# A change to a kernel

A Trainium2 kernel in raw Bass. Each change is traced through the code before it is run; then its result is given, and at the end why.

## The inputs

The reference program's inputs, by name, type and shape:

~~~text
L0_attn_a_x: float32 [2, 1024, 128]
L0_attn_a_Wq_w: float32 [128, 128]
L0_attn_a_Wq_b: float32 [128]
L0_attn_a_Wk_w: float32 [128, 128]
L0_attn_a_Wk_b: float32 [128]
L0_attn_a_Wv_w: float32 [128, 128]
L0_attn_a_Wv_b: float32 [128]
L0_attn_a_Wo_w: float32 [128, 128]
L0_attn_a_Wo_b: float32 [128]
L0_attn_b_norm_weight: float32 [128]
L0_attn_b_w_q: float32 [128, 128]
L0_attn_b_w_k: float32 [128, 128]
L0_attn_b_w_v: float32 [128, 128]
L0_attn_b_w_f: float32 [128, 128]
L0_attn_b_gnorm_weight: float32 [128]
L0_attn_b_w_o: float32 [128, 128]
L0_ffn_Wqkv: float32 [6, 128, 3072]
L0_ffn_q_scale: float32 [6, 64]
L0_ffn_k_scale: float32 [6, 64]
L0_ffn_Wo: float32 [6, 1024, 128]
L0_ffn_ln_g: float32 [6, 128]
L0_ffn_ln_b: float32 [6, 128]
L0_ffn_W1: float32 [6, 128, 682]
L0_ffn_b1: float32 [6, 682]
L0_ffn_W2: float32 [6, 341, 128]
L0_ffn_b2: float32 [6, 128]
~~~

## The kernel

This version passes the check below. Parts that the changes do not touch are left out, as marked.

~~~python
from contextlib import ExitStack
import concourse.bass as bass
from concourse import mybir
F32 = mybir.dt.float32
BF16 = mybir.dt.bfloat16
F32R = mybir.dt.float32r
ALU = mybir.AluOpType
ACT = mybir.ActivationFunctionType
AX = mybir.AxisListType
P = 128
B, T, D = 2, 1024, 128
N = B * T
CH = 512
# ... lines 14 to 17 left out
DEPTH, HEADS, DH, WIN = 6, 16, 64, 32
INNER = HEADS * DH
PAIRS = HEADS // 2
BLK = 64
NB = CH // BLK
KEYS = BLK + WIN
QK_SCALE = 8.0
FI = int(D * 4 * 2 / 3)
FT = -(-FI // P)
# ... lines 27 to 39 left out
SS_SCALE = 2.0 ** 16
SS_EPS = 1e-24 * SS_SCALE
SS_BACK = 8 * 0.6931471805599453
ONE = 1
def pipelined(eng, per, count, lag, slot, peel_last=False):
    def run(it, first=False, end=False):
        for j in range(lag if end else per):
            def unit(k, j=j):
                back, jj = divmod(j - k, per)
                if (first and back < 0) or (end and back >= 0):
                    return None
                return it + back, jj
# ... lines 52 to 59 left out
def hybrid_kernel(nc, w, c, out):
# ... lines 61 to 66 left out
    with ctx:
        ps = ctx.enter_context(nc.psum_tensor("ps", [P, 8 * CH], F32))
        bank = [ps[:, k * CH:(k + 1) * CH] for k in range(8)]
        wide = [ps[:, 4 * CH:6 * CH], ps[:, 6 * CH:8 * CH]]
# ... lines 71 to 93 left out
        def ln_act(act, n, after=None):
# ... lines 95 to 123 left out
        ss_eps = sb("ss_eps", [P, 1])
# ... lines 125 to 151 left out
        S = stack_semaphores(sem)
# ... lines 153 to 183 left out
def stage_a(nc, w, c, sem, bank, wide, xT, y, ident, identb, ln_pe, ln_act, ln_dve, cs, ln_call, cen, sqr, rstd,
# ... lines 185 to 195 left out
    def step_at(x):
        m, i = divmod(x, STEPS)
        c_, j = (0, i) if i < 4 else (1, i - 4)
        q0 = max(P * j, CH * c_)
        return m, c_, j, q0, CH * (c_ + 1)
    def is_diag(x):
        _, c_, j, _, _ = step_at(x)
# ... lines 203 to 232 left out
    with ExitStack() as st:
# ... lines 234 to 237 left out
        bias = sb("a_bias", [P, 4])
# ... lines 239 to 244 left out
        pT = sb("a_pT", [P, 3, 4, CH])
# ... lines 246 to 251 left out
        oT = sb("a_oT", [P, T])
# ... lines 253 to 264 left out
        st_mm, exp_done, mask_done, pv_mm, oz_cp = (sem("a_st_mm"), sem("a_exp_done"), sem("a_mask_done"),
# ... lines 266 to 280 left out
        with nc.Block() as block:
# ... lines 282 to 303 left out
            def _(pe):
# ... lines 305 to 333 left out
                def turned_scores(x, e):
                    m, c_, j, q0, q1 = step_at(x)
# ... lines 336 to 344 left out
                def values(x):
                    m, c_, j, q0, q1 = step_at(x)
                    b, qd = divmod(m, 4)
                    if j == 0:
                        pe.wait_ge(oz_cp, 2 * m + c_)
                    if is_diag(x):
                        pe.wait_ge(mask_done, diags_before(x) + 1)
                    else:
                        pe.wait_ge(exp_done, 4 * x + 4)
                    for e in range(4):
                        t = pe.matmul(bank[3][32 * e:32 * e + 32, q0 - CH * c_:CH], vz[:, QB * b + j, 4 * qd + e, :],
                                      pT[:, x % 3, e, 0:q1 - q0], start=(j == 0), stop=(q1 - q0 == P),
                                      skip_group_check=True)
                    t.then_inc(pv_mm, 1)
# ... lines 359 to 417 left out
            def _(act):
# ... lines 419 to 452 left out
                for x in range(LAST):
                    m, c_, j, q0, q1 = step_at(x)
# ... lines 455 to 543 left out
def stack(rep, ln_call, S, nc, w, c, bank, wide, xT, y, ident, identb, jmean, ln_eps, ss_eps, ss_back,
          ln_pe, ln_act, ln_dve, norm_done, cs, cen, sqr):
    with ExitStack() as st:
        def sb(name, shape, dt=F32):
            return st.enter_context(nc.sbuf_tensor(f"b{rep}_{name}", shape, dt))
        PAD = BLK
# ... lines 550 to 552 left out
        head_of = sb("head_of", [P, 32])
        take = sb("take", [P, 4, P], F32R)
        minus_hi = sb("minus_hi", [P, 1])
# ... lines 556 to 558 left out
        lng = sb("lng", [P, 2])
# ... lines 560 to 563 left out
        sq = sb("sq", [P, 4, CH])
        rn = sb("rn", [P, CH])
        rhi = sb("rhi", [P, CH], F32R)
        rsp = sb("rsp", [P, CH], F32R)
        prc = sb("prc", [P, 4, 2, CH])
        prs = sb("prs", [P, 2, 2, CH])
        sws = sb("sws", [P, 2, 2, CH])
        kr = sb("kr", [P, PAD + T])
        va = sb("va", [P, 2, 2, 1 + 2 * CH // P, P])
        vs = sb("vs", [P, 2, 2, 2 * CH // P, P])
        prob = sb("prob", [P, 4, NB, P])
        nmx = sb("nmx", [P, 2, NB])
        ssm = sb("ssm", [P, 2, NB])
        rinv = sb("rinv", [P, 2, NB])
        pT = sb("pT", [P, 2, 4, P])
        oT = sb("oT", [P, 2, CH])
        hid = sb("hid", [P, FT, CH])
        fin, gel = cen[:, 0, :], cen[:, 1:1 + FT, :]
        fsq, frs = sqr[:, 2, :], sqr[:, 3, :]
        L0 = DEPTH * rep
        FIRST = 2
        PER = 2 * 2 * PAIRS
        HALF = PER // 2
        FLAG = HALF + 3
        FSTEPS = 6
        LAG = 5
        ZERO = 8
        def um(u):
            return PER * (L0 + u[0]) + u[1], u[1] % 4
        def twos(u):
            return PER // 2 * (L0 + u[0]) + u[1] // 2
# ... lines 595 to 604 left out
        def ffn(u):
            if u is None or ending(u) or u[1] % HALF >= 2 * FSTEPS:
                return None, None, None
            which, step = divmod(u[1] % HALF, FSTEPS)
            k = 2 * (u[1] // HALF) + which
            return step, k, NC * (L0 + u[0]) + k
        def ffn_out(u):
            if u is None or ending(u) or u[1] % HALF not in (FSTEPS, 2 * FSTEPS):
                return None, None
            k = 2 * (u[1] // HALF) + u[1] % HALF // FSTEPS - 1
            return k, NC * (L0 + u[0]) + k
        UALL, CEND = PER * (L0 + DEPTH), NC * (L0 + DEPTH - 1) + 2
        more = prc[:, :, :, :].rearrange("p a b c -> p (a b) c")
        end_fin, end_fsq, end_frs = (fin, sqr[:, 0, :]), (fsq, sqr[:, 1, :]), (frs, sq[:, 0, :])
        end_gel, end_hid = (gel, sq[:, 1:1 + FT, :]), (hid[:, :, :], more[:, 0:FT, :])
# ... lines 620 to 623 left out
        def shifted(k):
            lo = k * CH + (k * CH % T == 0)
            return ((xs[0:BLK, cs(k)], y[0:BLK, cs(k)]),
                    (xs[BLK:P, lo:(k + 1) * CH], y[BLK:P, lo - 1:(k + 1) * CH - 1]))
        with nc.Block() as block:
            @block.sync
            def _(sp):
# ... lines 631 to 638 left out
                for dst, src in ((rot[:, :, :], c["rot"]), (band[:, :, :], c["band"]), (head_of[:, :], c["head_of"]),
                                 (prs[:, 0, 0, :].rearrange("p (s f) -> p s f", s=4), c["take"]),
                                 (minus_hi[:, :], c["minus_hi"])):
                    sp.dma_start(dst, src).then_inc(S["const_ld"], 16)
                for i, nm in enumerate(("L0_ffn_q_scale", "L0_ffn_k_scale")):
                    for h in range(2):
                        sp.dma_start(qks[h * DH:(h + 1) * DH, i, :], w[nm].rearrange("l p -> p l"), allow_slow_non_contiguous=True).then_inc(S["ld"], 16)
                sp.wait_ge(S["wqkv_ld"], ONE + 16 * (PAIRS * L0 + FIRST))
# ... lines 647 to 650 left out
                def slot(j, unit, sp=sp):
                    a, b, e = unit(0), unit(1), unit(5)
                    if e and closes(e) and not ending(e):
                        C = NC * (L0 + e[0]) + chunk(e)
                        sp.wait_ge(S["y_add"], ONE + um(e)[0] + 1)
                        sp.wait_ge(S["fin_done"], ONE + 32 * C)
                        for to, frm in shifted(chunk(e)):
                            sp.dma_start(to, frm).then_inc(S["fin_done"], 16)
                    if b:
                        U, r = um(b)
                        if r % 2:
                            g, at = group(b)[0], 4 * (r // 2)
                            sp.wait_ge(S["va_cp"], ONE + U + 1)
                            sp.wait_ge(S["vs_ld"], ONE + 16 * (U - 1))
                            sp.dma_start(vs[0:BLK, g, :, at:at + 4, :], va[BLK:P, g, :, at:at + 4, :]).then_inc(S["vs_ld"], 16)
                            sp.dma_start(vs[BLK:P, g, :, at:at + 4, :], va[0:BLK, g, :, at + 1:at + 5, :]).then_inc(S["vs_ld"], 16)
                        if b[1] > HALF and r == 3 and not (isinstance(b[0], int) and b[0] == DEPTH - 1):
                            sp.wait_ge(S["va_mm"], ONE + U + 1)
                            sp.wait_ge(S["wqkv_ld"], ONE + 16 * (PAIRS * (L0 + b[0] + 1) + pair(b) - 1))
                            load_qkv(b[0] + 1, pair(b) - 1)
                            load_qkv(b[0] + 1, pair(b))
                    if e:
                        U, r = um(e)
                        if e[1] > HALF and e[1] % 2 and not (isinstance(e[0], int) and e[0] == DEPTH - 1):
                            sp.wait_ge(S["wo_mm"], ONE + U + 1)
                            sp.wait_ge(S["wo_ld"], ONE + 16 * (PAIRS * (L0 + e[0] + 1) + pair(e)))
                            load_wo(e[0] + 1, pair(e))
                    if a and HALF <= j < HALF + 3:
# ... lines 679 to 683 left out
                        for dst, nm in ((lng[:, 0:1], "ln_g"), (lng[:, 1:2], "ln_b"), (b2[:, 0:1], "b2")):
# ... lines 685 to 692 left out
                        if j == HALF and not (isinstance(li, int) and li == 0):
                            sp.wait_ge(S["y_done"], ONE + NC * (L0 + li))
                        for dst, src in ffw[5 * (j - HALF):5 * (j - HALF) + 5]:
                            sp.dma_start(dst, src).then_inc(S["ffw_ld"], 16)
                    if a:
                        U, r = um(a)
                        sp.wait_ge(S["pk_done"], ONE + U + 1)
                        if b:
                            sp.wait_ge(S["add_done"], ONE + um(b)[0] + 1)
                        for h in range(4):
                            o = h ^ 1
                            sp.dma_start(sws[32 * o:32 * o + 32, r % 2, :, :], prs[32 * h:32 * h + 32, r % 2, :, :])\
                                .then_inc(S["swap_ld"], 16)
                    g = unit(FLAG)
                    ok, OC = ffn_out(g)
                    if ok is not None and not (isinstance(g[0], int) and g[0] == DEPTH - 1):
                        sp.wait_ge(S["y_done"], ONE + OC + 1)
                        sp.wait_ge(S["xin_done"], ONE + 16 * (2 * OC + 8))
                        for to, frm in shifted(ok):
                            sp.dma_start(to, frm).then_inc(S["xin_done"], 16)
                pipelined(sp, PER, DEPTH, LAG, slot, peel_last=True)
            @block.gpsimd
            def _(pool):
                if rep == 0:
                    for s in S.values():
                        pool.sem_inc(s, ONE)
                for t in (w1[:, :, :], w2[:, :, :], b1[:, :, :], kr[:, 0:PAD], va[:, :, :, 0, :], prob[:, :, :, 0:P - KEYS]):
                    pool.memset(t, 0.0).then_inc(S["zeroed"], 1)
                pool.wait_ge(S["zeroed"], ONE + ZERO * rep + 6)
                for b in range(B):
                    pool.memset(xs[BLK:P, b * T:b * T + 1], 0.0).then_inc(S["zeroed"], 1)
                def slot(j, unit, pool=pool):
                    v, u = unit(1), unit(3)
                    if u:
                        U, r = um(u)
                        pool.wait_ge(S["rinv_done"], ONE + U + 1)
                        pool.tensor_tensor(prob[:, r, :, P - KEYS:P], prob[:, r, :, P - KEYS:P],
                                           rinv[:, r % 2, :].rearrange("p (b a) -> p b a", a=1).broadcast_to([P, NB, KEYS]),
                                           ALU.mult).then_inc(S["pn_done"], 1)
                    if v:
                        U, r = um(v)
                        pool.wait_ge(S["swap_ld"], ONE + 64 * (U + 1))
                        pool.tensor_tensor(prc[:, r, :, :], prc[:, r, :, :], sws[:, r % 2, :, :], ALU.add)\
                            .then_inc(S["add_done"], 1)
                    step, k, C = ffn(unit(FLAG))
                    if step == 5:
                        pool.wait_ge(S["f_acp"], ONE + FT * C + FT)
                        pool.wait_ge(S["f_gelu"], ONE + C + 1)
                        pool.tensor_tensor(hid[:, :, :], hid[:, :, :], gel, ALU.mult).then_inc(S["f_hid"], 1)
                pipelined(pool, PER, DEPTH, LAG, slot)
            @block.tensor
            def _(pe):
# ... lines 745 to 747 left out
                def key_bank_free(u, pe=pe):
                    step, k, C = ffn(u)
                    if step == 0:
                        pe.wait_ge(S["f_cen"], ONE + C + 1)
                    elif step == 1:
                        pe.wait_ge(S["f_lnv"], ONE + C + 1)
                    elif step in (2, 3, 4):
                        pe.wait_ge(S["f_gcp"], ONE + FT * C + step - 1)
                def value_bank_free(u, pe=pe):
                    step, k, C = ffn(u)
                    ok, OC = ffn_out(u)
                    if step in (2, 3, 4):
# ... lines 760 to 776 stand in the diff
                    for o, e in ((0, 0), (1, 1), (1, 0), (0, 1)):
                        es = slice(e * DH, (e + 1) * DH)
                        pe.matmul(wide[0][o * BLK:(o + 1) * BLK, e * CH:e * CH + 4 * KEYS], identb[es, es],
                                  band[es, 1 if o or kb % 2 else 0, :], start=True, stop=False, skip_group_check=True)
                def values(d, h, pe=pe):
                    UD, kd = um(d)
                    g, pr, c2 = group(d)
                    pe.wait_ge(S["pt_cp"], ONE + 2 * UD + h + 1)
                    if h == 0:
                        pe.wait_ge(S["o_cp"], ONE + UD)
                        pe.wait_ge(S["vs_ld"], ONE + 64 * fours(d) + 32 * (kd % 2 + 1))
                    for m in range(2):
                        for o in range(2):
                            n = 2 * (2 * h + m) + o
                            v = va[:, g, pr, 1 + 4 * c2 + n // 2, :] if o else vs[:, g, pr, 4 * c2 + n // 2, :]
                            for e in range(2):
                                es = slice(e * DH, (e + 1) * DH)
                                t = pe.matmul(bank[7][es, n * BLK:(n + 1) * BLK], v[:, es],
# ... lines 795 to 812 stand in the diff
                        k = chunk(a)
                        W = wqkv[:, :, pair(a), :]
                        X = xs[:, cs(k)]
                        if isinstance(a[0], int) and a[0] == 0:
                            pe.wait_ge(S["wqkv_ld"], ONE + 16 * (PAIRS * L0 + (FIRST if j < 2 * FIRST else PAIRS)))
                        elif j < HALF and r == 0:
                            pe.wait_ge(S["wqkv_ld"], ONE + 16 * (PAIRS * (L0 + a[0]) + pair(a) + 2))
                        if j % HALF < 2:
                            pe.wait_ge(S["xin_done"], ONE + 16 * (8 * (L0 + a[0]) + 2 * (k + 1)))
                        pe.wait_ge(S["va_cp"], ONE + U)
# ... lines 823 to 868 stand in the diff
                        p0 = pair(a) - r // 2
                        for t in range(2):
                            at = (2 * (j // HALF) + r // 2) * CH + (2 * (r % 2) + t) * P
# ... lines 872 to 888 stand in the diff
                        pe.wait_ge(S["f_in"], ONE + C + 1)
                        if fk == 0:
                            pe.wait_ge(S["ffw_ld"], ONE + 208 * (L0 + f[0] + 1))
                        pe.matmul(bank[7], w1[:, 0, i * P:(i + 1) * P], fin, start=True, stop=True).then_inc(S["f_a"], 1)
                    if ok is not None:
                        pe.wait_ge(S["f_hid"], ONE + OC + 1)
                        for i in range(FT):
                            m = pe.matmul(bank[7], w2[:, i, :], hid[:, i, :], start=(i == 0), stop=(i == FT - 1))
                        m.then_inc(S["f_out"], 1)
                    if step in (0, 1, 2, 3, 4) and a:
                        pe.wait_ge(S["pk_done"], ONE + U + 1)
                    if step == 0:
                        pe.wait_ge(S["fin_done"], ONE + 32 * (C + 1))
                        pe.matmul(bank[1][:, :], jmean[:, :], xs[:, cs(fk)], start=True, stop=True).then_inc(S["f_mean"], 1)
                    elif step == 1:
                        pe.wait_ge(S["f_sq"], ONE + C + 1)
                        pe.matmul(bank[1][:, :], jmean[:, :], fsq, start=True, stop=True).then_inc(S["f_var"], 1)
                    elif step in (2, 3, 4):
                        pe.matmul(bank[1][:, :], w1[:, 1, i * P:(i + 1) * P], fin, start=True, stop=True).then_inc(S["f_g"], 1)
                pipelined(pe, PER, DEPTH, LAG, slot)
                pe.wait_ge(S["va_cp"], ONE + UALL)
                for n in range(2):
                    if n == 1:
                        pe.wait_ge(S["pk_done"], ONE + UALL)
# ... lines 913 to 915 left out
                pe.wait_ge(S["qn_done"], ONE + UALL)
                pe.wait_ge(S["exp_done"], ONE + UALL)
# ... lines 918 to 920 left out
                pe.wait_ge(S["pt_cp"], ONE + 2 * UALL)
                pe.wait_ge(S["o_cp"], ONE + UALL)
                pe.wait_ge(S["y_done"], ONE + CEND)
                pe.wait_ge(S["y_add"], ONE + UALL)
                for n in range(2):
                    pe.wait_ge(S["f_in"], ONE + CEND + n + 1)
# ... lines 927 to 937 left out
                            .then_inc(S["f_g"], 1)
                        pe.matmul(bank[end_a[n][i]], w1[:, 0, i * P:(i + 1) * P], end_fin[n], start=True, stop=True)\
                            .then_inc(S["f_a"], 1)
                pe.wait_ge(S["f_gcp"], ONE + FT * CEND + FT)
                pe.wait_ge(S["f_acp"], ONE + FT * CEND + FT)
                for n in range(2):
                    pe.wait_ge(S["f_hid"], ONE + CEND + n + 1)
                    for i in range(FT):
                        m = pe.matmul(bank[end_out[n]], w2[:, i, :], end_hid[n][:, i, :], start=(i == 0), stop=(i == FT - 1))
                    m.then_inc(S["f_out"], 1)
            @block.scalar
            def _(act):
# ... lines 950 to 971 stand in the diff
                    elif before in (2, 3, 4):
# ... lines 973 to 989 stand in the diff
                    if step == 1:
                        act.wait_ge(S["f_cen"], ONE + C + 1)
                        act.activation(fsq, fin, ACT.Square).then_inc(S["f_sq"], 1)
# ... lines 993 to 1026 stand in the diff
                        act.activation(gel, gel, ACT.Gelu).then_inc(S["f_gelu"], 1)
                pipelined(act, PER, DEPTH, LAG, slot)
                def last_shift(n, act=act):
                    act.wait_ge(S["y_add"], ONE + UALL - 1 + n)
                    act.wait_ge(S["va_mm"], ONE + UALL)
                    for to, frm in shifted(2 + n):
                        act.activation(to, frm, ACT.Copy).then_inc(S["fin_done"], 16)
                def last_square(n, act=act):
                    act.wait_ge(S["f_cen"], ONE + CEND + n + 1)
                    act.activation(end_fsq[n], end_fin[n], ACT.Square).then_inc(S["f_sq"], 1)
                def last_rstd(n, act=act):
                    act.wait_ge(S["f_var"], ONE + CEND + n + 1)
                    act.activation(end_frs[n], bank[end_var[n]], ACT.Ln, bias=ln_eps[:, 0:1]).then_inc(S["f_lnv"], 1)
                    act.wait_ge(S["f_lnv"], ONE + CEND + n + 1)
                    act.activation(end_frs[n], end_frs[n], ACT.Exp, scale=-0.5).then_inc(S["f_rstd"], 1)
                def last_in(n, act=act):
                    act.wait_ge(S["f_norm"], ONE + CEND + n + 1)
                    act.activation(end_fin[n], end_fin[n], ACT.Identity, bias=lng[:, 1:2]).then_inc(S["f_in"], 1)
                def last_gate(n, act=act):
                    for i in range(FT):
                        act.wait_ge(S["f_g"], ONE + FT * (CEND + n) + i + 1)
                        act.activation(end_gel[n][:, i, :], bank[end_g[n][i]], ACT.Identity, bias=b1[:, 1, i:i + 1])\
# ... lines 1049 to 1067 left out
            def _(dve):
# ... lines 1069 to 1075 left out
                dve.tensor_copy(take[:, :, :], prs[:, 0, 0, :].rearrange("p (s f) -> p s f", s=4)).then_inc(S["take_set"], 1)
                dve.wait_ge(norm_done, NC * (ln_call + 1))
                dve.wait_ge(S["take_set"], ONE + rep + 1)
                dve.wait_ge(S["ld"], ONE + 64 * (rep + 1))
                def products(U, r, a, i, done, dve=dve):
                    t = slice((r % 2) * CH, (r % 2 + 1) * CH)
                    scale = qks[:, i, a[0]:a[0] + 1] if isinstance(a[0], int) else qks[:, i, bass.ds(a[0], 1)]
                    dve.scalar_tensor_tensor(out=prc[:, r, i, :], in0=bank[i][:, :], scalar=scale,
                                             in1=rot[:, 2 * i, t], op0=ALU.mult, op1=ALU.mult)
                    dve.scalar_tensor_tensor(out=prs[:, r % 2, i, :], in0=bank[i][:, :], scalar=scale,
                                             in1=rot[:, 2 * i + 1, t], op0=ALU.mult, op1=ALU.mult).then_inc(S[done], 1)
                def slot(j, unit, dve=dve):
                    a, b, c_, d, f, f0 = unit(0), unit(2), unit(3), unit(5), unit(FLAG), unit(FLAG + 1)
# ... lines 1089 to 1110 stand in the diff
                    if before in (2, 3, 4):
                        i = before - 2
                        dve.wait_ge(S["f_a"], ONE + FT * C0 + i + 1)
                        dve.tensor_scalar(hid[:, i, :], bank[7], b1[:, 0, i:i + 1], None, ALU.add).then_inc(S["f_acp"], 1)
                    if ok is not None:
# ... lines 1116 to 1135 stand in the diff
                        dve.wait_ge(S["f_rstd"], ONE + C + 1)
                        if fk == 0:
                            dve.wait_ge(S["ffw_ld"], ONE + 208 * (L0 + f[0] + 1))
                        dve.scalar_tensor_tensor(out=fin, in0=fin, scalar=lng[:, 0:1], in1=frs,
# ... lines 1140 to 1158 stand in the diff
                        dve.wait_ge(S["y_done"], ONE + CEND - 1 + k)
                    else:
                        dve.wait_ge(S["y_add"], ONE + UALL - 3 + k)
                    dve.tensor_tensor(xT[:, cs(k)], xT[:, cs(k)], y[:, cs(k)], ALU.add).then_inc(S["x_done"], 1)
                def last_cen(n, dve=dve):
                    dve.wait_ge(S["f_mean"], ONE + CEND + n + 1)
                    dve.tensor_tensor(end_fin[n], xs[:, cs(2 + n)], bank[end_mean[n]], ALU.subtract).then_inc(S["f_cen"], 1)
                def last_norm(n, dve=dve):
                    dve.wait_ge(S["f_rstd"], ONE + CEND + n + 1)
                    dve.scalar_tensor_tensor(out=end_fin[n], in0=end_fin[n], scalar=lng[:, 0:1], in1=end_frs[n],
                                             op0=ALU.mult, op1=ALU.mult).then_inc(S["f_norm"], 1)
                def last_hidden(n, i, dve=dve):
                    dve.wait_ge(S["f_a"], ONE + FT * (CEND + n) + i + 1)
                    dve.tensor_scalar(end_hid[n][:, i, :], bank[end_a[n][i]], b1[:, 0, i:i + 1], None, ALU.add).then_inc(S["f_acp"], 1)
                def last_product(n, dve=dve):
                    dve.wait_ge(S["f_acp"], ONE + FT * (CEND + n) + FT)
                    dve.wait_ge(S["f_gelu"], ONE + CEND + n + 1)
                    dve.tensor_tensor(end_hid[n], end_hid[n], end_gel[n], ALU.mult).then_inc(S["f_hid"], 1)
                def last_out(n, dve=dve):
# ... lines 1178 to 1180 left out
                    dve.scalar_tensor_tensor(out=x, in0=bank[end_out[n]], scalar=b2[:, 0:1], in1=x, op0=ALU.add, op1=ALU.add)\
# ... lines 1182 to 1199 left out
def stage_c(nc, w, c, sem, ps, bank, xT, y, ident, jmean, ln_eps, cen, sqr, rstd, ln_pe, ln_act, ln_dve, norm_done, cs, ln_call):
    with ExitStack() as st:
        def sb(name, shape, dt=F32):
            return st.enter_context(nc.sbuf_tensor("c_" + name, shape, dt))
# ... lines 1204 to 1215 left out
        kv = sb("kv", [P, N // P, 2, D])
# ... lines 1217 to 1219 left out
        oT = sb("oT", [P, N])
# ... lines 1221 to 1255 left out
        def rms_act(act, n, src):
            act.preload_act_table_set("natural_log_exp_and_others")
            for k in range(NC):
                act.activation(sqr[:, k, :], src(k), ACT.Square).then_inc(rsq_done, 1)
            for k in range(NC):
                act.wait_ge(rms_mm, NC * n + k + 1)
                act.activation(rstd[:, k, :], bank[4 + k], ACT.Ln, bias=ln_eps[:, 0:1]).then_inc(rln_done, 1)
            for k in range(NC):
                act.wait_ge(rln_done, NC * n + k + 1)
                act.activation(rstd[:, k, :], rstd[:, k, :], ACT.Exp, scale=-0.5).then_inc(rrs_done, 1)
# ... lines 1266 to 1269 left out
        def rms_dve(dve, n, t):
            for k in range(NC):
                dve.wait_ge(rrs_done, NC * n + k + 1)
                dve.scalar_tensor_tensor(out=t(k), in0=t(k), scalar=gains[:, n:n + 1], in1=rstd[:, k, :],
                                         op0=ALU.mult, op1=ALU.mult).then_inc(rms_done, 1)
        def pbank(n):
            return bank[n % 8]
        def a_cols(b, t, i):
            at = b * T + t * P + i * CK
            return slice(at, at + CK)
# ... lines 1280 to 1401 left out
        pt_mm, pt_cp, zi_mm, zi_cp, wi_exp = sem("c_pt_mm"), sem("c_pt_cp"), sem("c_zi_mm"), sem("c_zi_cp"), sem("c_wi_exp")
# ... lines 1403 to 1421 left out
        with nc.Block() as block:
            @block.tensor
            def _(pe):
# ... lines 1425 to 1440 left out
                def turn(u, l, at):
                    for t in range(TU):
                        m = pe.transpose(by_half(ps[:, at:at + UW], t), W[:, u % 2, l, t, :], ident[:, :])
                    return m
# ... lines 1445 to 1526 left out
                def values(u):
                    pe.wait_ge(bl_done, u + 1)
                    for t in range(TU):
                        for i in range(2):
                            b, g = chunk(u, t, i)
                            at = (i * TU + t) * CK
                            for h in range(HG):
                                m = pe.matmul(bank[5][head(h), at:at + CK], H[head(h), b, DG:2 * DG, g],
                                              pi[head(h), u % 2, at:at + CK], start=True, stop=True)
                    m.then_inc(oi_mm, 1)
                    pe.wait_ge(bt_done, u + 1)
                    pe.wait_ge(t2_cp, min(u + 3, UN))
                    pe.wait_ge(pt_cp, min(u + 2, UN))
                    for i in range(2):
                        for t in range(TU):
                            for h in range(HG):
                                m = pe.matmul(bank[6 + i][head(h), t * CK:(t + 1) * CK], kv[half(i), TU * u + t, 1, head(h)],
                                              bT[half(i), h, t * CK:(t + 1) * CK], start=True, stop=True)
                    m.then_inc(oo_mm, 1)
# ... lines 1546 to 1590 left out
            def _(act):
# ... lines 1592 to 1625 left out
                def values(u):
                    act.wait_ge(oi_mm, u + 1)
                    if u >= 1:
                        act.wait_ge(o_add, u)
                    act.activation(oi[:, :], bank[5][:, 0:UW], ACT.Copy).then_inc(oi_cp, 1)
# ... lines 1631 to 1667 left out
            def _(dve):
# ... lines 1669 to 1734 left out
                def values(u):
                    dve.wait_ge(oo_mm, u + 1)
                    dve.wait_ge(oi_cp, u + 1)
                    dve.tensor_tensor(oT[:, cols(u)].rearrange("p (t i x) -> p i t x", t=TU, i=2),
                                      ps[:, 6 * CH:8 * CH].rearrange("p (i c) -> p i c", i=2)[:, :, 0:P].rearrange("p i (t x) -> p i t x", t=TU),
                                      oi[:, :].rearrange("p (i t x) -> p i t x", t=TU, i=2), ALU.add).then_inc(o_add, 1)
# ... lines 1741 to 1832 left out
def constants():
# ... lines 1834 to 1847 left out
    scale = base[None, :].astype(np.float64) ** power[:, None]
    scale = np.concatenate([scale, scale], -1)
# ... lines 1850 to 1864 left out
    at, half = np.arange(P) % CK, np.arange(P) // CK
# ... lines 1866 to 1897 left out
~~~

## The check

Each version is built for the chip and then run in the instruction-level simulator with its race detector on. The run must end, and the outputs must be finite and agree with the reference within bounds. A version can fail by a data race, a semaphore race, a deadlock, NaN or inf, wrong values, a read of memory that it has not written, or a refusal by the build. The simulator fills memory that was never written with NaN and refuses most reads of bytes that still belong to an earlier tile. The race detector takes semaphore waits and drains, with what follows from them, as order. Queue order serves between TensorE's matmuls and transposes, except in the row-tile case below; on another engine it does not order a compute instruction's write after an earlier compute instruction's read, whatever the distance. It also counts as data races, when nothing orders them, two engines on one PSUM bank and 32-partition quadrant, reads included; two matmuls from different row tiles of one tiling mode into one bank and quadrant; and two Pool instructions in which different Q7 cores both read or both write the same 16 partitions, the cores being counted from each operand's start partition. A wait on an engine's compute instruction covers its earlier compute instructions. Most reads of SBUF or PSUM bytes last written under another tensor's name are refused, padding included.

## Change 1, to the kernel above

~~~diff
--- before.py
+++ after.py
@@ -760,17 +760,17 @@
                         pe.wait_ge(S["f_acp"], ONE + FT * C + step - 1)
                     if ok is not None:
                         pe.wait_ge(S["y_done"], ONE + OC + 1)
-                def scores_ready(UB, pe=pe):
-                    pe.wait_ge(S["exp_done"], ONE + UB)
-                    pe.wait_ge(S["kn_done"], ONE + UB + 1)
-                def turn(UD, kd, h, b=None, pe=pe):
+                def scores_ready(UC, pe=pe):
+                    pe.wait_ge(S["exp_done"], ONE + UC)
+                    pe.wait_ge(S["kn_done"], ONE + UC + 1)
+                def turn(UD, kd, h, c_=None, pe=pe):
                     if h == 0:
                         pe.wait_ge(S["pn_done"], ONE + UD + 1)
                     pe.wait_ge(S["pt_cp"], ONE + 2 * UD + h)
                     for i in range(4):
                         e, m = divmod(i, 2)
-                        if i == 3 and b:
-                            scores_ready(um(b)[0])
+                        if i == 3 and c_:
+                            scores_ready(um(c_)[0])
                         t = pe.transpose(bank[6][:, i * P:(i + 1) * P], prob[:, kd, 4 * e + 2 * h + m, :], ident[:, :])
                     t.then_inc(S["t_mm"], 1)
                 def mask(kb, pe=pe):
@@ -795,18 +795,25 @@
                                               pT[:, h, 2 * e + m, o * BLK:(o + 1) * BLK],
                                               start=(n == 0), stop=(n == NB - 1), skip_group_check=True)
                     t.then_inc(S["pv_mm"], 1)
-                def strips(U, b, pe=pe):
+                def strips(U, d, pe=pe):
                     pe.wait_ge(S["sqk_done"], ONE + U + 1)
-                    if b:
-                        pe.wait_ge(S["qn_done"], ONE + um(b)[0] + 1)
+                    if d:
+                        pe.wait_ge(S["y_add"], ONE + um(d)[0])
                     for s in range(4):
-                        m = pe.matmul(bank[2][32 * s:32 * s + 32, :], head_of[:, :], sq[:, s, :],
+                        m = pe.matmul(bank[3][32 * s:32 * s + 32, :], head_of[:, :], sq[:, s, :],
                                       start=True, stop=True, skip_group_check=True)
                     m.then_inc(S["ss_mm"], 1)
+                def spreads(b, d, pe=pe):
+                    UB, kb = um(b)
+                    pe.wait_ge(S["split_done"], ONE + twos(b) + 1)
+                    pe.wait_ge(S["kn_done"], ONE + UB)
+                    pe.matmul(bank[2][:, :], take[:, 2 * (kb % 2), :], rsp[:, :], start=True, stop=True)
+                    if d:
+                        pe.wait_ge(S["pt_cp"], ONE + 2 * um(d)[0] + 2)
+                    pe.matmul(bank[6], take[:, 2 * (kb % 2) + 1, :], rsp[:, :], start=True, stop=True).then_inc(S["nb_mm"], 1)
                 def slot(j, unit, pe=pe):
-                    a, b, d, f, f0 = unit(0), unit(2), unit(4), unit(FLAG), unit(FLAG + 1)
+                    a, b, c_, d, f, f0 = unit(0), unit(2), unit(3), unit(4), unit(FLAG), unit(FLAG + 1)
                     step, fk, C = ffn(f)
-                    before = ffn(f0)[0]
                     ok, OC = ffn_out(f)
                     if a:
                         U, r = um(a)
@@ -823,46 +830,27 @@
                         pe.matmul(bank[0][:, :], W[:, 0, :], X, start=True, stop=True).then_inc(S["q_mm"], 1)
                     if d:
                         UD, kd = um(d)
-                    if d and before == 5:
-                        turn(UD, kd, 0)
-                    if b:
-                        UB, kb = um(b)
-                        pe.wait_ge(S["split_done"], ONE + twos(b) + 1)
-                        pe.wait_ge(S["kn_done"], ONE + UB)
-                        pe.matmul(bank[2][:, :], take[:, 2 * (kb % 2), :], rsp[:, :], start=True, stop=True)
-                        if d:
-                            pe.wait_ge(S["y_add"], ONE + UD)
-                        pe.matmul(bank[3][:, :], take[:, 2 * (kb % 2) + 1, :], rsp[:, :], start=True, stop=True)\
-                            .then_inc(S["nb_mm"], 1)
-                    if d and before != 5:
-                        turn(UD, kd, 0)
+                        turn(UD, kd, 0, c_)
+                    if c_:
+                        UC, kc = um(c_)
+                        if not d:
+                            scores_ready(UC)
+                        mask(kc)
+                        for m in range(4):
+                            for o, e in ((0, 0), (1, 1), (1, 0), (0, 1)):
+                                n = 2 * m + o
+                                at = PAD + (kc % 2) * CH + n * BLK - WIN
+                                es = slice(e * DH, (e + 1) * DH)
+                                g = pe.matmul(wide[0][o * BLK:(o + 1) * BLK, e * CH + m * KEYS:e * CH + (m + 1) * KEYS],
+                                              prc[es, kc, 0, n * BLK:(n + 1) * BLK], kr[es, at:at + KEYS],
+                                              start=False, stop=(m == 3), skip_group_check=True)
+                        g.then_inc(S["s_mm"], 1)
                     key_bank_free(f0)
                     if a:
                         pe.wait_ge(S["pk_done"], ONE + U)
                         pe.matmul(bank[1][:, :], W[:, 1, :], X, start=True, stop=True).then_inc(S["k_mm"], 1)
-                    if d and before == 5:
-                        turn(UD, kd, 1, b)
-                    if d and before != 5:
-                        turn(UD, kd, 1, b)
-                    if a and j % 2 and before != 5:
-                        strips(U, b)
-                    if b:
-                        if not d:
-                            scores_ready(UB)
-                        mask(kb)
-                        for m in range(4):
-                            for o, e in ((0, 0), (1, 1), (1, 0), (0, 1)):
-                                n = 2 * m + o
-                                at = PAD + (kb % 2) * CH + n * BLK - WIN
-                                es = slice(e * DH, (e + 1) * DH)
-                                g = pe.matmul(wide[0][o * BLK:(o + 1) * BLK, e * CH + m * KEYS:e * CH + (m + 1) * KEYS],
-                                              prc[es, kb, 0, n * BLK:(n + 1) * BLK], kr[es, at:at + KEYS],
-                                              start=False, stop=(m == 3), skip_group_check=True)
-                        g.then_inc(S["s_mm"], 1)
-                    value_bank_free(f0)
                     if d:
-                        values(d, 0)
-                        values(d, 1)
+                        turn(UD, kd, 1)
                     if a:
                         pe.wait_ge(S["sqq_done"], ONE + U + 1)
                         pe.wait_ge(S["pq_done"], ONE + U + 1)
@@ -872,17 +860,23 @@
                             m = pe.matmul(bank[0][:, 2 * t * P:2 * (t + 1) * P], xs[:, at:at + P], wqkv[:, 2, p0:p0 + 2, :].rearrange("p a f -> p (a f)"),
                                           start=(t == 0), stop=(t == 1), skip_group_check=True)
                         m.then_inc(S["va_mm"], 1)
-                    if a and j % 2 and before == 5:
-                        strips(U, b)
+                    if a and j % 2:
+                        strips(U, d)
+                    value_bank_free(f0)
+                    if d:
+                        values(d, 0)
+                        values(d, 1)
+                    if b:
+                        spreads(b, d)
                     if d:
                         if isinstance(d[0], int) and d[0] == 0:
                             pe.wait_ge(S["wo_ld"], ONE + 16 * PAIRS * (L0 + 1))
                         elif d[1] < HALF and d[1] % 2 == 0:
                             pe.wait_ge(S["wo_ld"], ONE + 16 * (PAIRS * (L0 + d[0]) + pair(d) + 1))
                         pe.wait_ge(S["o_cp"], ONE + UD + 1)
-                        if not b:
-                            pe.wait_ge(S["kn_done"], ONE + PER * (L0 + DEPTH))
                         pe.wait_ge(S["y_add"], ONE + UD)
+                        if a and j % 2:
+                            pe.wait_ge(S["ln_done"], ONE + twos(a) + 1)
                         pe.matmul(bank[3][:, :], wo[:, pair(d), :], oT[:, kd % 2, :], start=True, stop=True).then_inc(S["wo_mm"], 1)
                     if step in (2, 3, 4):
                         i = step - 2
@@ -950,22 +944,29 @@
                 ln_act(act, ln_call)
                 act.preload_act_table_set("natural_log_exp_and_others")
                 def slot(j, unit, act=act):
-                    a, b, d, f, f0 = unit(0), unit(2), unit(4), unit(FLAG), unit(FLAG + 1)
+                    a, c_, d, f, f0 = unit(0), unit(3), unit(4), unit(FLAG), unit(FLAG + 1)
                     step, fk, C = ffn(f)
                     before, fk0, C0 = ffn(f0)
                     def turned(h):
                         act.wait_ge(S["t_mm"], ONE + 2 * UD + h + 1)
                         act.activation(pT[:, h, :, :], bank[6].rearrange("p (i q) -> p i q", i=4), ACT.Copy)\
                             .then_inc(S["pt_cp"], 1)
+                    def query_squares():
+                        act.wait_ge(S["pq_done" if before == 5 else "q_mm"], ONE + U + 1)
+                        act.activation(sq[:, 2 * (r % 2), :], bank[0][:, :], ACT.Square).then_inc(S["sqq_done"], 1)
                     def inverse_norms(n):
                         act.wait_ge(S["ss_mm"], ONE + n + 1)
                         act.wait_ge(S["split_done"], ONE + n)
-                        act.activation(rn[:, :], bank[2][:, :], ACT.Ln, bias=ss_eps[:, 0:1], scale=SS_SCALE)\
+                        act.activation(rn[:, :], bank[3][:, :], ACT.Ln, bias=ss_eps[:, 0:1], scale=SS_SCALE)\
                             .then_inc(S["ln_done"], 1)
                         act.wait_ge(S["ln_done"], ONE + n + 1)
                         act.activation(rhi[:, :], rn[:, :], ACT.Exp, bias=ss_back[:, 0:1], scale=-0.5).then_inc(S["hi_done"], 1)
                         act.wait_ge(S["hi_done"], ONE + n + 1)
                         act.activation(rn[:, :], rn[:, :], ACT.Exp, bias=ss_back[:, 0:1], scale=-0.5).then_inc(S["rn_done"], 1)
+                    if a:
+                        U, r = um(a)
+                    if d:
+                        UD, kd = um(d)
                     if before == 1:
                         act.wait_ge(S["f_var"], ONE + C0 + 1)
                         act.activation(frs, bank[1][:, :], ACT.Ln, bias=ln_eps[:, 0:1]).then_inc(S["f_lnv"], 1)
@@ -973,17 +974,12 @@
                         i = before - 2
                         act.wait_ge(S["f_g"], ONE + FT * C0 + i + 1)
                         act.activation(gel[:, i, :], bank[1][:, :], ACT.Identity, bias=b1[:, 1, i:i + 1]).then_inc(S["f_gcp"], 1)
-                    if before == 5 and d:
-                        UD, kd = um(d)
-                        turned(1)
-                    if a:
-                        U, r = um(a)
-                        act.wait_ge(S["pq_done" if before == 5 else "q_mm"], ONE + U + 1)
-                        act.activation(sq[:, 2 * (r % 2), :], bank[0][:, :], ACT.Square).then_inc(S["sqq_done"], 1)
+                    if a and before != 5:
+                        query_squares()
                     if d:
-                        UD, kd = um(d)
-                        if before != 5:
-                            turned(0)
+                        turned(0)
+                    if a and before == 5:
+                        query_squares()
                     if before == 1:
                         act.wait_ge(S["f_lnv"], ONE + C0 + 1)
                         act.activation(frs, frs, ACT.Exp, scale=-0.5).then_inc(S["f_rstd"], 1)
@@ -993,34 +989,32 @@
                     if a:
                         act.wait_ge(S["k_mm"], ONE + U + 1)
                         act.activation(sq[:, 2 * (r % 2) + 1, :], bank[1][:, :], ACT.Square).then_inc(S["sqk_done"], 1)
-                    if d and before != 5:
+                    if d:
                         turned(1)
-                    if a and j % 2 and before != 5:
-                        inverse_norms(twos(a))
-                    if d:
-                        act.wait_ge(S["pv_mm"], ONE + 2 * UD + 2)
-                        act.activation(oT[:, kd % 2, :], bank[7], ACT.Copy).then_inc(S["o_cp"], 1)
-                    if step == 2:
-                        act.wait_ge(S["f_norm"], ONE + C + 1)
-                        act.activation(fin, fin, ACT.Identity, bias=lng[:, 1:2]).then_inc(S["f_in"], 1)
                     if before == 5:
                         act.preload_act_table_set("natural_log_exp_and_others")
+                    if c_:
+                        UC, kc = um(c_)
+                        act.wait_ge(S["smax_done"], ONE + UC + 1)
+                        for i in range(NB):
+                            e, m = divmod(i, 4)
+                            g = act.activation(prob[:, kc, i, P - KEYS:P], wide[0][:, e * CH + m * KEYS:e * CH + (m + 1) * KEYS],
+                                               ACT.Exp, bias=nmx[:, kc % 2, i:i + 1])
+                        g.then_inc(S["exp_done"], 1)
                     if a:
                         act.wait_ge(S["va_mm"], ONE + U + 1)
                         at = 1 + 4 * (r // 2) + 2 * (r % 2)
                         act.activation(va[:, group(a)[0], :, at:at + 2, :].rearrange("p e t d -> p t e d"),
                                        bank[0][:, :].rearrange("p (t e d) -> p t e d", t=2, e=2), ACT.Copy)\
                             .then_inc(S["va_cp"], 1)
-                    if a and j % 2 and before == 5:
+                    if step == 2:
+                        act.wait_ge(S["f_norm"], ONE + C + 1)
+                        act.activation(fin, fin, ACT.Identity, bias=lng[:, 1:2]).then_inc(S["f_in"], 1)
+                    if d:
+                        act.wait_ge(S["pv_mm"], ONE + 2 * UD + 2)
+                        act.activation(oT[:, kd % 2, :], bank[7], ACT.Copy).then_inc(S["o_cp"], 1)
+                    if a and j % 2:
                         inverse_norms(twos(a))
-                    if b:
-                        UB, kb = um(b)
-                        act.wait_ge(S["smax_done"], ONE + UB + 1)
-                        for i in range(NB):
-                            e, m = divmod(i, 4)
-                            g = act.activation(prob[:, kb, i, P - KEYS:P], wide[0][:, e * CH + m * KEYS:e * CH + (m + 1) * KEYS],
-                                               ACT.Exp, bias=nmx[:, kb % 2, i:i + 1])
-                        g.then_inc(S["exp_done"], 1)
                     if step == 5:
                         act.preload_act_table_set("gelu_and_others")
                         act.wait_ge(S["f_gcp"], ONE + FT * C + FT)
@@ -1089,22 +1083,11 @@
                     step, fk, C = ffn(f)
                     before, fk0, C0 = ffn(f0)
                     ok, OC = ffn_out(f0)
-                    follows = before in (0, 2, 4) or ok is not None
-                    if b and j % 2 == 0 and not follows:
-                        n = twos(b)
-                        dve.wait_ge(S["rn_done"], ONE + n + 1)
-                        dve.scalar_tensor_tensor(out=rsp[:, :], in0=rhi[:, :].bitcast(F32), scalar=minus_hi[:, 0:1], in1=rn[:, :],
-                                                 op0=ALU.mult, op1=ALU.add).then_inc(S["split_done"], 1)
                     if d:
                         UD, kd = um(d)
                         ys = y[:, cs(chunk(d))]
                         dve.wait_ge(S["wo_mm"], ONE + UD + 1)
                         dve.tensor_tensor(ys, bank[3][:, :], ys, ALU.add).then_inc(S["y_add"], 1)
-                    if b and j % 2 == 0 and follows:
-                        n = twos(b)
-                        dve.wait_ge(S["rn_done"], ONE + n + 1)
-                        dve.scalar_tensor_tensor(out=rsp[:, :], in0=rhi[:, :].bitcast(F32), scalar=minus_hi[:, 0:1], in1=rn[:, :],
-                                                 op0=ALU.mult, op1=ALU.add).then_inc(S["split_done"], 1)
                     if before == 0:
                         dve.wait_ge(S["f_mean"], ONE + C0 + 1)
                         dve.tensor_tensor(fin, xs[:, cs(fk0)], bank[1][:, :], ALU.subtract).then_inc(S["f_cen"], 1)
@@ -1116,20 +1099,10 @@
                         dve.wait_ge(S["f_out"], ONE + OC + 1)
                         dve.scalar_tensor_tensor(out=y[:, cs(ok)], in0=bank[7], scalar=b2[:, 0:1], in1=y[:, cs(ok)],
                                                  op0=ALU.add, op1=ALU.add).then_inc(S["y_done"], 1)
-                    if before == 5 and unit(4):
-                        V, kv = um(unit(4))
-                        dve.wait_ge(S["pv_mm"], ONE + 2 * V)
-                        dve.wait_ge(S["t_mm"], ONE + 2 * V + 1)
-                        dve.tensor_copy(pT[:, 0, :, :], bank[6].rearrange("p (i q) -> p i q", i=4)).then_inc(S["pt_cp"], 1)
-                    if b:
-                        UB, kb = um(b)
-                        dve.wait_ge(S["add_done"], ONE + UB + 1)
-                        dve.wait_ge(S["nb_mm"], ONE + UB + 1)
-                        dve.tensor_tensor(prc[:, kb, 0, :], prc[:, kb, 0, :], bank[2][:, :], ALU.mult).then_inc(S["qn_done"], 1)
-                        at = PAD + (kb % 2) * CH
-                        dve.tensor_tensor(kr[:, at:at + CH], prc[:, kb, 1, :], bank[3][:, :], ALU.mult).then_inc(S["kn_done"], 1)
                     if a:
                         U, r = um(a)
+                        if b:
+                            dve.wait_ge(S["swap_ld"], ONE + 64 * (U - 1))
                         dve.wait_ge(S["q_mm" if before == 5 else "sqq_done"], ONE + U + 1)
                         products(U, r, a, 0, "pq_done")
                     if step == 2:
@@ -1140,19 +1113,31 @@
                                                  op0=ALU.mult, op1=ALU.mult).then_inc(S["f_norm"], 1)
                     if c_:
                         UC, kc = um(c_)
+                        sc = wide[0][:, :].rearrange("p (h c) -> p h c", h=2)[:, :, 0:4 * KEYS]\
+                            .rearrange("p h (i k) -> p h i k", k=KEYS)
+                        dve.wait_ge(S["s_mm"], ONE + UC + 1)
+                        dve.tensor_reduce(nmx[:, kc % 2, :], sc, AX.X, ALU.max, negate=True).then_inc(S["smax_done"], 1)
+                    if b and j % 2 == 0:
+                        n = twos(b)
+                        dve.wait_ge(S["rn_done"], ONE + n + 1)
+                        dve.scalar_tensor_tensor(out=rsp[:, :], in0=rhi[:, :].bitcast(F32), scalar=minus_hi[:, 0:1], in1=rn[:, :],
+                                                 op0=ALU.mult, op1=ALU.add).then_inc(S["split_done"], 1)
+                    if a:
+                        dve.wait_ge(S["sqk_done"], ONE + U + 1)
+                        products(U, r, a, 1, "pk_done")
+                    if c_:
                         dve.wait_ge(S["exp_done"], ONE + UC + 1)
                         dve.tensor_reduce(ssm[:, kc % 2, :], prob[:, kc, :, P - KEYS:P], AX.X, ALU.add)\
                             .then_inc(S["ssum_done"], 1)
                         dve.wait_ge(S["ssum_done"], ONE + UC + 1)
                         dve.reciprocal(rinv[:, kc % 2, :], ssm[:, kc % 2, :]).then_inc(S["rinv_done"], 1)
                     if b:
-                        sc = wide[0][:, :].rearrange("p (h c) -> p h c", h=2)[:, :, 0:4 * KEYS]\
-                            .rearrange("p h (i k) -> p h i k", k=KEYS)
-                        dve.wait_ge(S["s_mm"], ONE + UB + 1)
-                        dve.tensor_reduce(nmx[:, kb % 2, :], sc, AX.X, ALU.max, negate=True).then_inc(S["smax_done"], 1)
-                    if a:
-                        dve.wait_ge(S["sqk_done"], ONE + U + 1)
-                        products(U, r, a, 1, "pk_done")
+                        UB, kb = um(b)
+                        dve.wait_ge(S["add_done"], ONE + UB + 1)
+                        dve.wait_ge(S["nb_mm"], ONE + UB + 1)
+                        dve.tensor_tensor(prc[:, kb, 0, :], prc[:, kb, 0, :], bank[2][:, :], ALU.mult).then_inc(S["qn_done"], 1)
+                        at = PAD + (kb % 2) * CH
+                        dve.tensor_tensor(kr[:, at:at + CH], prc[:, kb, 1, :], bank[6], ALU.mult).then_inc(S["kn_done"], 1)
                 pipelined(dve, PER, DEPTH, LAG, slot)
                 def add_x(k, dve=dve):
                     if k < 2:
~~~

### Trace

1. Hunks in order.
 - PE helpers: `scores_ready` and `turn` now take c_, and `if i == 3 and c_` holds the score waits.
 - `strips` moves from bank 2 to bank 3, waiting `y_add`. New `spreads` writes bank 2 and bank 6, waiting `split_done`, `kn_done` and `pt_cp`.
 - PE slot: order becomes q matmul, turn 0, mask and scores of c_ (unit 3), k matmul, turn 1, value projection, strips, values, spreads, wo. The wo part gains `ln_done`.
 - ACT slot: scores' Exp moves to c_, `turned(0)` is always on ACT, Ln reads bank 3, `query_squares` becomes a helper, and the late copies are reordered.
 - DVE slot: split, max, key products, sums, then qn and kn come last. kn reads `bank[6]`. The bank 6 copy into pT is gone. A `swap_ld` wait is added.

2. Positions. Call the slot s in steady state. PE has a = s, b = s-2, c_ = s-3, d = s-4. DVE has the same a, b and c_, but d = unit(5) = s-5. Pool multiplies unit(3) = s-3 and adds unit(1) = s-1. Unit numbers serve as U values, with ONE dropped.

3. Does bank 2 keep its order? `spreads` writes bank 2 after `kn_done >= UB`, so kn of unit UB-1 is complete. DVE issues qn before kn, and a wait on kn covers the earlier instruction qn, the only bank 2 reader. Strips and Ln have left bank 2. That bank is clean.

4. Does bank 3 hold strips and wo without a clash? In an odd slot s, strips wait `y_add >= UD`, so unit s-5's read of bank 3 is finished. Ln reads bank 3, and wo afterwards waits `ln_done >= twos(a)+1`. In an even slot, wo waits `y_add >= UD`; the preceding Ln was already awaited by the previous odd slot's wo. With no d in the prologue, slot 1 strips and slot 3 strips: the second waits `sqk_done` of unit 3, and ACT issues that square after slot 1's inverse norms in its own queue, so the wait covers the Ln. Bank 3 closes.

5. Does bank 6 keep its order in the direction transposes to spreads? `spreads(b, d)` waits `pt_cp >= 2*UD+2`, so ACT's `turned(1)` for this slot's d has read bank 6 before the second matmul overwrites it. That direction is ordered.

6. The other direction: the spread of one slot is read by DVE as `dve.tensor_tensor(kr[:, at:at + CH], prc[:, kb, 1, :], bank[6], ALU.mult)`, and the next slot's `turn` overwrites it. Which wait stands between? Take slots 3 and 4, where no ffn step is active.
 - Slot 3: b = unit 1. PE writes bank 6 and increments `nb_mm` to 2. DVE, at the very end of its slot 3, waits `nb_mm >= 2`, reads bank 2, then bank 6, then raises `kn_done` to 2.
 - Slot 4: a = 4, c_ = 1, d = 0. PE waits `va_cp >= 4`, issues the q matmul, then `turn(0, 0, 0, c_)`.
 - In `turn`: `pn_done >= 1`, `pt_cp >= 0`, then i = 0, 1, 2 transpose into `bank[6][:, i * P:(i + 1) * P]`. Only at i == 3 does `scores_ready(1)` wait `kn_done >= 2`.

 So three transposes write bank 6 before the wait that covers kn of unit 1.

7. Could an earlier wait imply that kn by itself?
 - `pn_done >= 1`: Pool multiplies unit 0 in slot 3 after `rinv_done >= 1`. DVE issues reciprocal of unit 0 in slot 3 before the qn and kn of unit 1. The reciprocal therefore says nothing about kn.
 - Pool's preceding instruction is the add of an earlier unit, dependent on `swap_ld`, again earlier than this kn.
 - `va_cp >= 4`: ACT's copy of unit 3 in slot 3 follows the Exp of unit 0, which needed `smax_done` 1. DVE issues that maximum before kn too.
 - In slot 3, `spreads` itself waits only `kn_done >= 1`, which is unit 0.
 - In a steady slot the previous wo adds `o_cp`, `y_add` and `ln_done`; `y_add` comes from the start of DVE's slot, and the ACT ones rest on nothing after it. The ffn tail's `pk_done >= U+1` is also issued before the sums and kn.
 - In slot 4 neither `xin_done` nor `wqkv_ld` carries kn of unit 1.

 Nothing orders them. The printed lines of `turn` and the slot's start are complete here, so no hidden wait can stand between.

8. Is it a fault under the check's rules? The transposes are TensorE writes to all 128 partitions of bank 6. DVE reads that same bank and columns 0 to 383 as well as the rest. The Trainium skill's page "PSUM — Partial Sum Buffer" says that two engines on one bank and quadrant at once raise a collision and the hardware does not arbitrate. Even apart from the collision, this is an unordered write after read of the same bytes, and stale norm factors would corrupt `kr`. In the old order the i == 3 placement guarded only wide[0], banks 4 and 5, which the mask writes later; bank 6 was not part of what `kn_done` protected.

9. A later slot, s = 20: c_ = 17, d = 16. PE waits `pn_done >= 17`, from rinv of unit 16, issued by DVE in slot 19 ahead of kn(17). The same gap recurs in every slot with both c_ and d. In the last tail slot c_ is None and `turn` has no score wait at all, but there the scores of the last unit were already preceded by `scores_ready` in the previous slot.

10. Could the run stop earlier in a deadlock? PE slot s needs kn of s-3 from DVE slot s-1, which needs `nb_mm` from PE slot s-1. DVE's split in an even slot needs `rn_done` from ACT's previous slot, whose `ss_mm` comes from that slot's strips. ACT's Exp needs `smax_done`, after `s_mm`, which PE issues before the k matmul. wo's `ln_done` needs only `ss_mm`, issued earlier in the same PE slot, and `o_cp` after `pv_mm`. No cycle shows.

11. Other new accesses. `bank[6]` as a DVE operand beside an SBUF `prc` is one PSUM input, which is legal. rsp is rewritten by the split only after the previous slot's DVE waits on `nb_mm`, so PE has read it. The added product guard `swap_ld >= 64*(U-1)` covers unit U-2's reads of prs parity r%2, so prs closes as well.

12. Weighing: the waits close banks 2 and 3, prs and rsp, and no deadlock appears. The one open pair is the i = 0 to 2 transposes into bank 6 against DVE's kn read, unordered on every schedule and first met in slot 4. The forecast is a data race on PSUM bank 6.

Verdict before the run: it fails with a data race (chance of passing: 4 in 100).

### Result

The version failed with a data race.

~~~text
PsumBankConflict: PSUM bank conflict (core 0): PE WRITE(ps) and the earlier DVE READ(ps) both use PSUM bank 6, partitions 0-31, and nothing orders them: the earlier instruction is DVE instruction #352 and engine PE is only synchronized with DVE instructions through #350.
Prior Instruction I-14465 : DVE TensorTensor out=[dt.float32@b0_kr_set+576:[[1088, 128], [1, 512]]] in=[dt.float32@b0_prc_set+1536:[[4096, 128], [1, 512]], dt.float32@ps_set+3072:[[4096, 128], [1, 512]]] op=AluOpType.mult  update:S[b_kn_done]++1
Current Instruction I-6842 :  PE Matmult wait:S[b_pt_cp]>=1 out=[dt.float32@ps_set+3072:[[4096, 128], [1, 128]]] in=[dt.float32@ident_set:[[128, 128], [1, 128]], dt.float32@b0_prob_set:[[4096, 128], [1, 128]]] start_tensor_calc=True stop_tensor_calc=True is_transpose=True tile_size=(128, 128) tile_position=(0, 0) 
~~~

## Trying a fix

Step 6 found this fault. DVE #352 is unit 1's kn: 3072 is bank 6, 1536 unit 1's key half. The PE transpose is unit 0's i = 0, in slot 4. The synchronization through #350 stops short of #352, so the `kn_done` wait must precede all four transposes.

~~~diff
--- before.py
+++ after.py
@@ -768,8 +768,8 @@
                         pe.wait_ge(S["pn_done"], ONE + UD + 1)
                     pe.wait_ge(S["pt_cp"], ONE + 2 * UD + h)
+                    if c_:
+                        scores_ready(um(c_)[0])
                     for i in range(4):
                         e, m = divmod(i, 2)
-                        if i == 3 and c_:
-                            scores_ready(um(c_)[0])
                         t = pe.transpose(bank[6][:, i * P:(i + 1) * P], prob[:, kd, 4 * e + 2 * h + m, :], ident[:, :])
                     t.then_inc(S["t_mm"], 1)
~~~

Every `turn(UD, kd, 0, c_)` now waits for kn of the unit last spread into bank 6, and `turn(UD, kd, 1)` follows in queue order. In the last tail slot, the previous slot's wait already covered the last kn. No wait is new, and the three transposes it now precedes do not feed that kn, which needs only the previous slot's work, so no cycle appears. A second fault hidden behind the first remains the main risk, chiefly in left-out lines. Chance of passing: 87 in 100.

The patched version passed the check.

The run confirms the cure in the simulator, and no second fault showed; the patched version was not run on a chip. "Every `turn(UD, kd, 0, c_)`" is too wide: in the last tail slot `c_` is None, so no `kn_done` wait stands there. The moved `exp_done` wait adds no order, since `pn_done` already implies it. The slot could also wait just before calling `turn`.

## Why change 1 failed

The check decides it: two engines on one PSUM bank and quadrant need an order, reads included. Before the change kn read bank 3, so the late `kn_done` wait had only to come before the scores and the later wo matmul; in these slots bank 6 was read only by the copies into `pT`, and `pt_cp` covered those. A chip is exposed too: the PSUM page says collisions are not arbitrated and colliding reads mostly return wrong data.

The trace in hindsight. Steps 6 and 7 decided it; step 6 holds, and so does the conclusion of step 7. The message confirms units 0 and 1 and slot 4.

Step 4 is false at slot 4: "already awaited by the previous odd slot's wo". Slot 3 has no d, hence no wo; `o_cp` >= ONE + UD + 1 covers that Ln, since ACT issues the copy after it.

Step 10 is false in "`ln_done` needs only `ss_mm`": `inverse_norms` also waits `split_done`, ONE + n. That split comes from DVE's previous slot, so no cycle follows.

Five smaller statements are false too, and none changes the verdict. Step 1 puts the split before the maximum; the diff has the maximum first. Step 7 says that the ACT waits rest on nothing after `y_add`; `o_cp` follows the Exp, which waits for `smax_done`, raised after `y_add` but still before kn. It also calls Pool's preceding add that of an earlier unit; it is unit 1's own, for which this kn waits through `add_done`. Step 8 says that the old i == 3 wait guarded only `wide[0]`; its `kn_done` part guarded `kr` for the scores and bank 3 for the wo matmul, as the old `if not b` line shows. Step 8 also speaks of stale norm factors; a late kn would read the transposed probabilities written over the norm factors.

The patched version's pass settles, in the simulator, the doubts on banks 2 and 3, `rsp`, `prs` and deadlock. The unit offsets rested on the partly left-out `pipelined`.

To carry over. When a reordered pipeline gives a PSUM bank a second use, check that the next writer's first instruction, not only its last, is ordered after the new reader, by its own wait or by an earlier one. Trace whether its other waits reach past instructions issued before that read.
